# A change to a kernel

A Trainium2 kernel in raw Bass. Each change is traced through the code before it is run; then its result is given, and at the end why.

## The inputs

From the reference program:

~~~python
kernel_name = 'mk_adaln_d2_jaxref_r8_ff32f7'
~~~

The reference program's inputs, by name, type and shape:

~~~text
L0_attn_x: float32 [1, 1024, 512]
L0_attn_Wq: float32 [512, 512]
L0_attn_Wk: float32 [128, 512]
L0_attn_Wv: float32 [128, 512]
L0_attn_Wo: float32 [512, 512]
L0_ffn_gate_w: float32 [512, 8]
L0_ffn_up_w: float32 [512, 1024]
L0_ffn_down_w: float32 [1024, 512]
L0_ffn_fc1_w: float32 [512, 256]
L0_ffn_fc2_w: float32 [256, 512]
L0_ffn_expert_w: float32 [256, 256]
L0_ffn_ln_gamma: float32 [512]
L0_ffn_ln_beta: float32 [512]
L0_c: float32 [1, 512]
L0_wmod: float32 [512, 3072]
L1_attn_w_down: float32 [128, 512]
L1_attn_b_down: float32 [128]
L1_attn_w_up: float32 [512, 128]
L1_attn_b_up: float32 [512]
L1_attn_gate1: float32 []
L1_attn_hy_in_w: float32 [552, 128]
L1_attn_hy_conv_w: float32 [288, 1, 7]
L1_attn_hy_conv_b: float32 [288]
L1_attn_hy_dt_bias: float32 [4]
L1_attn_hy_A_log: float32 [4]
L1_attn_hy_D: float32 [4]
L1_attn_hy_fcD_w: float32 [4, 256]
L1_attn_hy_norm_w: float32 [256]
L1_attn_hy_out_w: float32 [128, 256]
L1_ffn_w1: float32 [1376, 512]
L1_ffn_w3: float32 [1376, 512]
L1_ffn_w2: float32 [512, 1376]
L1_ffn_lora_A1: float32 [16, 512]
L1_ffn_lora_B1: float32 [1376, 16]
L1_ffn_lora_A3: float32 [16, 512]
L1_ffn_lora_B3: float32 [1376, 16]
L1_ffn_lora_A2: float32 [16, 1376]
L1_ffn_lora_B2: float32 [512, 16]
L1_c: float32 [1, 512]
L1_wmod: float32 [512, 3072]
~~~

## The kernel

This version passes the check below. Parts that the changes do not touch are left out, as marked.

~~~python
from contextlib import ExitStack
import concourse.bass as bass
from concourse import mybir
F32 = mybir.dt.float32
F32R = mybir.dt.float32r
BF16 = mybir.dt.bfloat16
ALU = mybir.AluOpType
ACT = mybir.ActivationFunctionType
AXX = mybir.AxisListType.X
P = 128
T = 1024
D = 512
NT = T // P
KC = D // P
HALF = T // 2
NKV, G, DH = 8, 4, 16
KROWS = 6 * DH
# ... lines 18 to 29 left out
HT_W, ACT_W, WR_W = 0, 8192, 8192 + 22528
X_B = SB0 + 4 * AR_WORDS
XN_B = X_B + 16384
RAW_B = XN_B + 8192
FULL_B = RAW_B + 8192
MISC_B = FULL_B + 4096
HT_B = SB0
ACT_B = SB0 + 4 * ACT_W
WR_B = SB0 + 4 * WR_W
# ... lines 39 to 41 left out
        self.at = {}
    def add(self, name):
        assert name not in self.at, name
        self.at[name] = (self.n, 0)
        self.n += 1
# ... lines 47 to 50 left out
    def before(self, name, turn=0):
        base, per = self.at[name]
        return base + turn * per if per else base
class Banks:
    def __init__(self):
        self.count = [0] * 8
        self.at = {}
        self.next = 0
    def add(self, name, bank=None):
        assert name not in self.at, name
        if bank is None:
            bank = self.next
            self.next = (self.next + 1) % 8
        self.at[name] = (bank, self.count[bank], 0)
        self.count[bank] += 1
# ... lines 66 to 76 left out
    def get(self, name, turn=0):
        b, c, per = self.at[name]
        return b, (c + turn * per if per else c)
# ... lines 80 to 90 left out
MIXER_POOL.remove(("ln", 0, 1))
MIXER_POOL.insert(1, ("ln", 0, 1))
W2_PIECES = (HC1 + 1) // 2
# ... lines 94 to 111 stand in the diff
        for c in range(KC):
            banks.add(("aT", hf, c))
    def turned(L, hf):
        for c in range(KC):
            banks.add(("ln", L, hf, c))
# ... lines 117 to 120 left out
    for hf in range(2):
# ... lines 122 to 128 left out
    for hf in range(2):
# ... lines 130 to 136 left out
    for kind, y, hf in MIXER:
# ... lines 138 to 163 left out
    for hf in range(2):
# ... lines 165 to 172 left out
    banks.loop([x for j in range(2) for x in
                [("lora", "L", j), ("lora3", "L", j), ("h1", "L", j, 0), ("h3", "L", j, 0),
                 ("h1", "L", j, 1), ("h3", "L", j, 1)]], HC1 // 2 - 1)
    for k in range(W2_AHEAD):
        banks.add(("lora2", k))
    for hf in range(2):
# ... lines 179 to 209 left out
    for hf in range(2):
# ... lines 211 to 213 left out
    for hf in range(2):
# ... lines 215 to 263 left out
ROUNDS = NT + 1
# ... lines 265 to 282 left out
def adaln_two_blocks(nc, a, out):
    banks, pieces, prods = plan()
    with ExitStack() as ctx:
        cursor = [MISC_B]
        def at(name, shape, dt, offset=None):
            if offset is None:
                offset = cursor[0]
                size = 4 if dt in (F32, F32R) else 2
                for n in shape[1:]:
                    size *= n
                cursor[0] += (size + 31) // 32 * 32
            return nc.alloc_sbuf_tensor_at(name, shape, dt, offset=offset)
        def sem(name):
            return ctx.enter_context(nc.semaphore(name))
# ... lines 297 to 307 left out
        K = 256
        hT = [ar(HT_W, KC, T), ar(HT_W + KC * T, KC, T)]
        x = at("x", [P, NT, D], F32, X_B)
        xnb = at("xnb", [P, 4, D], F32, XN_B)
        raw = at("raw", [P, 2, 1024], F32, RAW_B)
        full = at("full", [P, 2, D], F32, FULL_B)
        Qst = at("Qst", [99, NKV, G, T], BF16, ACT_B)
        Kst = at("Kst", [99, NKV, T], BF16, ACT_B + 65536)
        vtok = at("vtok", [P, NT, P], F32, ACT_B + 81920)
        wq2 = at("wq2", [P, 1024], F32, ACT_B + 81920)
        vr = at("vr", [P, NT, 32], F32, ACT_B + 81920 + 4096)
        mt = at("mt", [32, 2, P], F32, ACT_B + 81920 + 5120)
        mparts = at("mparts", [32, 3, P], BF16, ACT_B + 81920 + 6144)
        maskb = at("maskb", [P, 2, P], BF16, ACT_B + 81920 + 7168)
        Wqkv = [ar(WR_W, KC, 768), ar(WR_W + 3072, KC, 768)]
# ... lines 323 to 328 stand in the diff
        wm0 = at("wm0", [P, KC, 1024], F32, ACT_B)
        wmr = at("wmr", [P, KC, MODW], F32, WR_B)
        att = at("att", [P, NT, D], F32, WR_B + 16 * 1024)
        pr = at("pr", [P, PRING, D], F32, HT_B)
        ot = at("ot", [P, 2, D], F32, HT_B + PRING * 2048)
# ... lines 334 to 336 left out
        lraw = at("lraw", [P, 720], F32, XN_B)
# ... lines 338 to 405 left out
        nm = at("nm", [P, G * NT], F32)
        rec = at("rec", [P, 2, G, 4], F32)
        top = at("top", [P, NT, 8], F32)
        s2 = at("s2", [P, NT], F32)
        ones = at("ones", [P, P], F32)
# ... lines 411 to 418 stand in the diff
        read_b = [sem(f"bank{b}_read") for b in range(8)]
        raw_in = [sem(f"raw{s}_loaded") for s in range(2)]
        piece_done, piece_scaled = sem("piece_split"), sem("piece_scaled")
        x_in = [sem(f"x_half{h}_loaded") for h in range(2)]
# ... lines 423 to 427 left out
        ln_hi, ln_lo_v, ln_lo_g = sem("ln_hi_ready"), sem("ln_lo_by_vector"), sem("ln_lo_by_gpsimd")
        rope_sw, rope_sin, rope_q = sem("rope_swapped"), sem("rope_sin_applied"), sem("rope_done")
# ... lines 430 to 438 stand in the diff
        modrow_out, wmr_in = sem("mod_piece_stored"), sem("mod_weights_loaded")
        t_full, exp_done, pv_done = sem("scoresT_ready"), sem("exp_done"), sem("pv_done")
        vr_ready, o_copied = sem("v_of_head_ready"), sem("ctx_copied")
        lraw_in, lpart_ready, lpart_out, lst_in = (sem("lora_loaded"), sem("lora_parts_ready"),
# ... lines 443 to 462 left out
        def filled(eng, job, turn=0):
            b, n = banks.get(job, turn)
            eng.wait_ge(full_b[b], n + 1)
            return b
        def evacuated(eng, job, turn=0):
            b, n = banks.get(job, turn)
            eng.wait_ge(read_b[b], n + 1)
        def bank_of(eng, job, turn=0):
            b, n = banks.get(job, turn)
            if not (isinstance(n, int) and n == 0):
                eng.wait_ge(read_b[b], n)
            return b
        def piece_slot(name):
            return pieces.at[name][0] % 2
        def raw_loaded(eng, name, turn=0):
            base, per = pieces.at[name]
            eng.wait_ge(raw_in[base % 2], 16 * (base // 2 + 1) + (8 * per * turn if per else 0))
            return base % 2
        def weights(eng, name, turn=0):
            eng.wait_ge(piece_done, pieces.before(name, turn) + 1)
        def turned_chunk(c):
            return full[:, c, :] if c < 2 else xnb[:, c, :]
        def ln_split(eng, L, hf):
            eng.wait_ge(ln_lo_v, 2 * (2 * L + hf) + 2)
            eng.wait_ge(ln_lo_g, 2 * (2 * L + hf) + 2)
        class Chain:
            def __init__(self, eng, s):
                self.eng, self.s, self.n, self.turn = eng, s, 0, None
            def link(self, ins):
                ins.then_inc(self.s, 1)
                self.n += 1
                if self.turn is None:
                    self.eng.wait_ge(self.s, self.n)
                else:
                    self.eng.wait_ge(self.s, self.turn * self.per + self.n)
            def tick(self, ins):
                ins.then_inc(self.s, 1)
# ... lines 500 to 503 left out
                self.turn, self.per, self.at = turn, per, self.n
            def leave(self, turns):
# ... lines 506 to 511 stand in the diff
        block = ctx.enter_context(nc.Block())
        @block.sync
        def _(sp):
            def load_piece(name, src, cols_, turn=0):
                n = pieces.before(name, turn)
                s = piece_slot(name)
                if not (isinstance(n, int) and n < 2):
                    sp.wait_ge(piece_done, n - 1)
                sp.dma_start(raw[:, s, 0:cols_], src).then_inc(raw_in[s], 16)
            sp.dma_start(cols[:, 0:18], a["cols"]).then_inc(c_in, 16)
            for t in range(4):
                sp.dma_start(x[:, t, :], a["x"][t * P:(t + 1) * P, :]).then_inc(x_in[0], 16)
            sp.dma_start(wm0[:, :, :].rearrange("p c n -> p (c n)"), a["wm0"]).then_inc(wm0_in, 16)
            sp.dma_start(ident[:, :], a["ident"]).then_inc(ident_in, 16)
            for k in range(2):
                load_piece(("wqkv", k), a["wqkv"][:, 1024 * k:1024 * (k + 1)], 1024)
            sp.dma_start(wq2[:, :], a["wqkv"][:, 2048:3072]).then_inc(wq2_in, 16)
            for t in range(4, 8):
                sp.dma_start(x[:, t, :], a["x"][t * P:(t + 1) * P, :]).then_inc(x_in[1], 16)
# ... lines 531 to 559 stand in the diff
                    sp.dma_start(Qst[KROWS + q:KROWS + q + 1, bass.ds(h, 1), :, :].rearrange("p n g t -> p (n g t)"),
                                 mparts[:, q, :]).then_inc(mrow_in, 16)
                sp.wait_ge(s_read, slots_before(h, NS + 1) + 1)
                for blk in range(2):
                    sp.dma_start(mscr[blk, bass.ds(h * MODW, MODW)].rearrange("(q n) -> q n", n=MODW // 4),
                                 full[16 * blk:16 * blk + 97:32, 0, 0:MODW // 4]).then_inc(modrow_out, 16)
                if more:
# ... lines 567 to 574 stand in the diff
            sp.wait_ge(modrow_out, 32 * NKV)
            def row(k):
                return mscr[0 if k < 4 else 1, k * D:(k + 1) * D].rearrange("(o n) -> o n", o=1).to_broadcast([P, D])
            def rowin(name):
                return a[name].rearrange("(o n) -> o n", o=1).to_broadcast([P, D])
# ... lines 580 to 591 left out
            sp.wait_ge(s_read, ctx_at(NKV - 1) + 2)
# ... lines 593 to 640 left out
        def _(pe):
            def mm(outp, lhs, rhs, start, stop):
                return nc.tensor.matmul(outp, lhs, rhs, start=start, stop=stop, skip_group_check=True)
            def mm3(outp, lhs, rhs, start, stop):
                mm(outp, lhs[0], rhs[0], start, False)
                mm(outp, lhs[0], rhs[1], False, False)
                return mm(outp, lhs[1], rhs[0], False, stop)
            def hilo(pair, f):
                return f(pair[0]), f(pair[1])
            def ln_turn(L, hf):
                pe.wait_ge(ln_xn, 8 * L + 4 * hf + 4)
                for c in range(KC):
                    b = bank_of(pe, ("ln", L, hf, c))
                    for t in range(4):
                        last = nc.tensor.transpose(ps[:, b, t * P:(t + 1) * P], xnb[:, t, c * P:(c + 1) * P],
                                                   ident[:, :])
                    last.then_inc(full_b[b], 1)
# ... lines 658 to 667 left out
            last.then_inc(full_b[b], 1)
            evacuated(pe, "mod0")
            pe.wait_ge(ident_in, 16)
            b = bank_of(pe, "mod0T")
            for k in range(2):
# ... lines 673 to 697 stand in the diff
                w = width(i, kh)
                before = slots_before(h, s)
                if not isinstance(before, int) or before >= 2:
# ... lines 701 to 738 left out
            def pv_round(n, r):
                if r == 0:
                    pe.wait_ge(vr_ready, n + 1)
# ... lines 742 to 748 left out
                last.then_inc(pv_done, 1)
# ... lines 750 to 756 left out
            def head_body(n, nxt, nxt2, ctx):
                todo = body_steps(nxt, nxt2, ctx)
                for k in range(NTU):
                    t_unit(n, k)
                    if k % 4 == 1:
                        if k > 4:
                            pv_round(n, k // 4 - 1)
                        elif not (isinstance(n, int) and n == 0):
                            pv_round(n - 1, ROUNDS - 1)
# ... lines 766 to 771 stand in the diff
                        elif what == "mod":
# ... lines 773 to 790 stand in the diff
            head_body(NKV - 2, True, False, True)
            head_body(NKV - 1, False, False, True)
            pv_round(NKV - 1, ROUNDS - 1)
            ctx_turn(NKV - 1, ctx_at(NKV - 1))
            pe.wait_ge(s_read, ctx_at(NKV - 1) + 2)
            pe.wait_ge(modc_in, 32)
            b = bank_of(pe, "modT")
            nc.tensor.transpose(ps[:, b, 0:40], full[0:40, 1, 0:P], ident[0:40, 0:40]).then_inc(full_b[b], 1)
            for hf in range(2):
                for c in range(KC):
# ... lines 801 to 803 left out
                    last.then_inc(full_b[b], 1)
            weights(pe, ("wo", 1))
            for t in range(NT):
# ... lines 807 to 813 left out
                last.then_inc(full_b[b], 1)
                if t == 5:
                    ln_turn(1, 0)
            for hf in range(2):
# ... lines 818 to 823 left out
                last.then_inc(full_b[b], 1)
                for m in range(2):
# ... lines 826 to 829 left out
                    last.then_inc(full_b[b], 1)
# ... lines 831 to 878 left out
            def lora(name, c, turn=0):
# ... lines 880 to 886 left out
            for kind, y, hf in MIXER:
                src = mid if y == 0 else hob
# ... lines 889 to 974 left out
            def down(q, c, t):
                b = bank_of(pe, ("down", q, t)) if c == 0 else banks.get(("down", q, t))[0]
                last = mm3(ps[:, b, :], hilo(gT, lambda h: h[:, c, tl(4 * q + t)]), W2[c], c == 0, c == HC1 - 1)
                if c == HC1 - 1:
                    last.then_inc(full_b[b], 1)
# ... lines 980 to 994 left out
        def _(act):
            A = nc.scalar.activation
            chain = Chain(act, act_c)
            def ln_full(L, hf, c, scale, bias):
# ... lines 999 to 1004 left out
                A(turned_chunk(c), ps[:, b, :], ACT.Identity, scale=scale, bias=bias).then_inc(read_b[b], 1)
            def split_hi(job, dst):
                b = filled(act, job)
                A(dst, ps[:, b, :], ACT.Copy).then_inc(sp_hi, 1)
            tok = [slice(0, HALF), slice(HALF, T)]
            act.wait_ge(c_in, 16)
            A(sce[:, :], cols[:, 0:9], ACT.Exp, scale=-1.0).then_inc(c_exp, 1)
            b = filled(act, "mod0")
            A(full[:, 0, 0:256], ps[:, b, 0:256], ACT.Copy).then_inc(read_b[b], 1)
            def wqkv_hi(k):
                if k < 2:
                    src = raw[:, raw_loaded(act, ("wqkv", k)), :]
                else:
                    act.wait_ge(wq2_in, 16)
                    src = wq2[:, :]
                A(Wqkv[0].rearrange("p c n -> p (c n)")[:, 1024 * k:1024 * k + 1024], src, ACT.Copy).then_inc(wq_hi, 1)
            wqkv_hi(0)
            evacuated(act, "mod0T")
            for c in range(2):
                ln_full(0, 0, c, mod0c[:, 4 + c:5 + c], mod0c[:, c:c + 1])
            wqkv_hi(1)
            wqkv_hi(2)
            for c in range(2, KC):
# ... lines 1028 to 1061 stand in the diff
                    act.wait_ge(s_full, ctx_at(n - 1) + 2)
                for b in range(2):
                    A(ot[:, b, :], ps[:, 6 + b, :], ACT.Copy).then_inc(o_copied, 1)
            def head_body(n, first):
                for k in range(NTU):
# ... lines 1067 to 1069 left out
                    if k >= PRING or not first:
                        act.wait_ge(pv_done, n * ROUNDS + (k - PRING) // 4 + 1)
                    A(pr[:, k % PRING, :], ps[:, 4 + k % 2, :], ACT.Exp, scale=float(DH) ** -0.5).then_inc(exp_done, 1)
# ... lines 1073 to 1081 left out
            for hf in range(2):
# ... lines 1083 to 1085 left out
                A(lg[:, tok[hf]], ps[0:NE, b, :], ACT.Copy).then_inc(read_b[b], 1)
                for m in range(2):
                    split_hi(("fc1", hf, m), lat[0][:, m, tok[hf]])
            def relu_unit(i, j, hf):
# ... lines 1090 to 1092 left out
                A(full[:, s, :], ps[:, b, :], ACT.Relu).then_inc(pr_first, 1)
# ... lines 1094 to 1207 left out
        def _(dve):
            V = nc.vector
            chain = Chain(dve, dve_c)
            link = chain.link
# ... lines 1212 to 1214 left out
            def ln_finish(L, hf):
                chain.wait()
                for t in range(4):
                    ins = V.bn_aggr(mv[:, hf, t, :], st[:, t, :])
# ... lines 1219 to 1222 left out
            def ln_norm(L, hf):
# ... lines 1224 to 1226 left out
                for t in range(4):
                    V.tensor_scalar(xnb[:, t, :], x[:, 4 * hf + t, :], mv[:, hf, t, 0:1], rs[:, hf, t:t + 1],
                                    ALU.subtract, ALU.mult).then_inc(ln_xn, 1)
            def ln_hi_(L, hf, between=None):
                for c in range(KC):
                    n = 8 * L + 4 * hf + c
                    if c == 2 and between:
                        between()
                    evacuated(dve, ("ln", L, hf, c))
                    V.tensor_copy(hT[0][:, c, tok[hf]], turned_chunk(c)).then_inc(ln_hi, 1)
                    if c % 2:
                        dve.wait_ge(ln_hi, n + 1)
                        V.tensor_tensor(hT[1][:, c, tok[hf]], turned_chunk(c), hT[0][:, c, tok[hf]].bitcast(F32),
                                        ALU.subtract).then_inc(ln_lo_v, 1)
            def split_lo(order_n, job, hi, dst):
                dve.wait_ge(sp_hi, order_n + 1)
                b = banks.get(job)[0]
                V.tensor_tensor(dst, ps[:, b, :], hi.bitcast(F32), ALU.subtract).then_inc(read_b[b], 1)
# ... lines 1245 to 1253 left out
            link(V.tensor_scalar(sce[:, :], sce[:, :], 1.0, None, ALU.add))
            link(V.reciprocal(sce[:, :], sce[:, :]))
            V.tensor_tensor(sc32[:, :, :, :].rearrange("p k l m -> p l k m"),
                            cols[:, 0:8].rearrange("p (l k) -> p l k", l=2).unsqueeze(3).to_broadcast([P, 2, KC, 16]),
                            sce[:, 0:8].rearrange("p (l k) -> p l k", l=2).unsqueeze(3).to_broadcast([P, 2, KC, 16]),
# ... lines 1259 to 1265 stand in the diff
                V.tensor_tensor(Wqkv[1].rearrange("p c n -> p (c n)")[:, 2048:3072], wq2[:, :],
                                Wqkv[0].rearrange("p c n -> p (c n)")[:, 2048:3072].bitcast(F32),
                                ALU.subtract).then_inc(wq2_done, 1)
            def first_modulation():
                dve.wait_ge(ident_in, 16)
                V.tensor_copy(identb[:, :], ident[:, :]).then_inc(k_ones, 1)
                b = filled(dve, "mod0T")
                cview = ps[:, b, 0:256].rearrange("p (k q m) -> p q k m", k=2, m=32)[:, :, :, 0]
                link(V.tensor_copy(mod0c[:, 0:4].rearrange("p (q k) -> p q k", k=2), cview[:, 0:2, :]))
                V.tensor_scalar(mod0c[:, 4:8].rearrange("p (q k) -> p q k", k=2), cview[:, 2:4, :], 1.0, None, ALU.add)\
                    .then_inc(read_b[b], 1)
            for hf in range(2):
                dve.wait_ge(x_in[hf], 64)
                for t in range(4):
                    ln_stat(hf, t)
                ln_finish(0, hf)
                ln_norm(0, hf)
# ... lines 1283 to 1289 stand in the diff
            link(V.tensor_copy(maskb[:, :, :].rearrange("p a b -> p (a b)"), rq[0][:, 0:2 * P]))
# ... lines 1291 to 1301 stand in the diff
                    V.tensor_tensor(rq[n % 3][:, :], ps[:, b, :], cosb[:, tok[hf]], ALU.mult).then_inc(read_b[b], 1)
                if n:
# ... lines 1304 to 1312 stand in the diff
                slot = s % 2
                w = width(i, kh)
                per = min(heads, 512 // w)
# ... lines 1316 to 1319 left out
            def maxima(h):
# ... lines 1321 to 1326 left out
                V.tensor_scalar(mt[:, 0, :], ps[0:32, 0, 0:P], -1.0, None, ALU.mult).then_inc(s_read, 1)
# ... lines 1328 to 1331 left out
                V.tensor_tensor(mparts[:, 2, :], mt[:, 1, :], mparts[:, 1, :], ALU.subtract).then_inc(mt_parts, 1)
# ... lines 1333 to 1335 left out
                V.tensor_copy(full[:, 0, 0:MODW // 4], ps[:, 2, 0:MODW // 4]).then_inc(s_read, 1)
            def ctx_norm(n):
                for b in range(2):
# ... lines 1339 to 1341 left out
                    V.tensor_tensor(att[:, 4 * b:4 * b + 4, bass.ds(n * G * DH, G * DH)]
                                    .rearrange("p i (g d) -> p g i d", g=G),
                                    v[:, :, :, 0:DH], rec[:, b, :, :].unsqueeze(3).to_broadcast([P, G, 4, DH]),
                                    ALU.mult).then_inc(s_read, 1)
            def head_body(n, nxt, nxt2, ctx):
                for _, what, d, s in body_steps(nxt, nxt2, ctx):
                    if what == "s":
                        s_unit(n + d, s)
                    elif what == "max":
# ... lines 1351 to 1364 stand in the diff
            chain.leave(NKV - 3)
            head_body(NKV - 2, True, False, True)
            dve.wait_ge(ga_in, 16)
# ... lines 1368 to 1374 left out
            V.tensor_scalar(modc[:, 32:36], modc[:, 32:36], 1.0, None, ALU.add).then_inc(read_b[b], 1)
# ... lines 1376 to 1380 left out
            def add_x(job, t, other):
                b = filled(dve, job)
                V.tensor_tensor(x[:, t, :], ps[:, b, :], other, ALU.add).then_inc(read_b[b], 1)
# ... lines 1384 to 1406 left out
            for t in range(NT):
                ins = V.max(top[:, t, :], ps[:, b, NE * t:NE * t + NE])
            ins.then_inc(read_b[b], 1)
# ... lines 1410 to 1599 left out
            def merge2(c):
# ... lines 1601 to 1603 left out
                V.scalar_tensor_tensor(out=r, in0=ps[:, b, :], scalar=2.0, in1=r, op0=ALU.mult, op1=ALU.add)\
                    .then_inc(read_b[b], 1)
                evacuated(dve, ("lora2", c))
                V.tensor_tensor(r, r, gb1[:, :], ALU.mult).then_inc(w2_scaled, 1)
# ... lines 1608 to 1616 left out
        def _(pool):
            chain = Chain(pool, pool_c)
            link = chain.link
            tok = [slice(0, HALF), slice(HALF, T)]
            def tscopy(dst, src):
                return nc.gpsimd.tensor_scalar(dst, src, 1.0, 0.0, ALU.mult, ALU.add)
            def split(name, n, hi, lo, turn=0, loaded=False, last=True, at=0):
# ... lines 1624 to 1629 left out
                ins = nc.gpsimd.tensor_tensor(lo, r, hi.bitcast(F32), ALU.subtract)
                if last:
                    ins.then_inc(piece_done, 1)
            count = nc.gpsimd.alloc_register("count_waited_for")
            def wait_before(sem_, value):
                if isinstance(value, int):
                    pool.wait_ge(sem_, value)
                else:
                    nc.gpsimd.reg_add(count, value, 0)
                    pool.wait_ge(consts, 1)
                    pool.wait_ge(sem_, count)
# ... lines 1641 to 1643 left out
            def ln_lo_(L, hf):
                for c in range(0, KC, 2):
                    n = 8 * L + 4 * hf + c
                    pool.wait_ge(ln_hi, n + 1)
                    nc.gpsimd.tensor_tensor(hT[1][:, c, tok[hf]], turned_chunk(c), hT[0][:, c, tok[hf]].bitcast(F32),
                                            ALU.subtract).then_inc(ln_lo_g, 1)
            wq = [w.rearrange("p c n -> p (c n)") for w in Wqkv]
            def wqkv_lo(k):
                pool.wait_ge(wq_hi, k + 1)
# ... lines 1653 to 1658 stand in the diff
            ln_lo_(0, 0)
# ... lines 1660 to 1694 stand in the diff
                link(nc.gpsimd.tensor_tensor(r, r, gabc[:, :], ALU.mult))
                split(("wo", k), D, Wo[0][:, j, :], Wo[1][:, j, :], loaded=True, last=half == 1, at=D * half)
            split("fc1", 1024, Wf1[0].rearrange("p a b c -> p (a b c)"), Wf1[1].rearrange("p a b c -> p (a b c)"))
            pool.wait_ge(s_read, ctx_at(NKV - 1) + 2)
# ... lines 1699 to 1704 left out
            def up_pieces(turn, j):
# ... lines 1706 to 1714 left out
                nc.gpsimd.tensor_tensor(Wd0[1][:, bass.ds(c, 1), :].rearrange("p o n -> p (o n)"),
                                        raw[:, piece_slot(("down", j)), 0:D],
                                        Wd0[0][:, bass.ds(c, 1), :].rearrange("p o n -> p (o n)").bitcast(F32),
                                        ALU.subtract).then_inc(piece_done, 1)
# ... lines 1719 to 1789 left out
            for c in range(HC1):
                pool.wait_ge(w_hi, HC1 + c + 1)
                ins = nc.gpsimd.tensor_tensor(W2[c][1], raw[:, piece_slot(("w2", c // 2)), D * (c % 2):D * (c % 2) + D],
# ... lines 1793 to 1795 left out
def _rope(np):
# ... lines 1797 to 1799 left out
    lo, hi = 1024 / 4.0, 1024 / 1.0
# ... lines 1801 to 1808 left out
def _layout(np, i):
# ... lines 1810 to 1815 left out
    wq = g("L0_attn_Wq").T.reshape(D, NKV, G, DH).transpose(0, 2, 1, 3).reshape(D, D)
# ... lines 1817 to 1875 left out
~~~

## The check

Each version is built for the chip and then run in the instruction-level simulator with its race detector on. The run must end, and the outputs must be finite and agree with the reference within bounds. A version can fail by a data race, a semaphore race, a deadlock, NaN or inf, wrong values, a read of memory that it has not written, or a refusal by the build. The simulator fills memory that was never written with NaN and refuses most reads of bytes that still belong to an earlier tile.

## Change 1, to the kernel above

~~~diff
--- before.py
+++ after.py
@@ -94,18 +94,17 @@
 W2_AHEAD = 4
 def plan():
     banks, pieces, prods = Banks(), Order(), Order()
-    banks.add("mod0")
-    banks.add("mod0T")
+    banks.add("mod0", bank=0)
+    banks.add("mod0T", bank=1)
     for c in range(KC):
-        banks.add(("ln", 0, 0, c))
-    for hf in range(2):
-        for m in range(6):
-            banks.add(("qkv", hf, m))
-            if (hf, m) == (0, 0):
-                for c in range(KC):
-                    banks.add(("ln", 0, 1, c))
-    for hf in range(2):
-        banks.add(("vT", hf))
+        banks.add(("ln", 0, 0, c), bank=2 + c)
+    banks.add(("k", 0), bank=6)
+    for c in range(KC):
+        banks.add(("ln", 0, 1, c), bank=c)
+    for name, b in ((("q", 0, 0), 7), (("k", 1), 4), (("q", 0, 1), 5), (("v", 0), 6), (("v", 1), 7),
+                    (("q", 1, 0), 4), (("q", 1, 1), 5), (("vT", 0), 6), (("vT", 1), 7), (("q", 2, 0), 4),
+                    (("q", 2, 1), 5), (("q", 3, 0), 6), (("q", 3, 1), 7)):
+        banks.add(name, bank=b)
     banks.attn = list(banks.count)
     banks.add("modT")
     for hf in range(2):
@@ -323,6 +322,10 @@
         cosb = at("cosb", [P, T], F32, WR_B + 24 * 1024)
         sinb = at("sinb", [P, T], F32, WR_B + 28 * 1024)
         rsw = at("rsw", [P, 2, HALF], F32, WR_B + 32 * 1024)
+        qraw = [raw[:, 0, :], raw[:, 1, :], at("qraw3", [P, T], F32, XN_B)[:, :]]
+        qsw = [at(f"qsw{k}", [P, T], F32, b)[:, :] for k, b in ((1, WR_B + 32 * 1024), (2, XN_B + 4096), (3, HT_B + 28 * 1024))]
+        qacc = at("qacc", [P, T], F32, WR_B + 36 * 1024)
+        qparts = at("qparts", [P, 3, T], BF16, WR_B + 40 * 1024)
         rq = [at(f"rq{k}", [P, HALF], F32, WR_B + b * 1024) for k, b in enumerate((36, 38, 46))]
         parts = [at(f"parts{k}", [P, 3, HALF], BF16, b)
                  for k, b in enumerate((WR_B + 40 * 1024, WR_B + 43 * 1024, XN_B))]
@@ -411,8 +414,9 @@
         assert cursor[0] <= 229344, cursor[0]
         C_C, C_G, C_BD, C_CW, C_CB, C_D, C_NW = 0, 8, 9, 10, 12, 14, 16
         ps = ctx.enter_context(nc.psum_tensor("ps", [P, 8, 512], F32))
-        qscr = nc.dram_tensor("q_parts", (3, DH, NKV, G, T), BF16, kind="Internal").ap()
-        kscr = nc.dram_tensor("k_parts", (3, DH, NKV, T), BF16, kind="Internal").ap()
+        qscr = nc.dram_tensor("q_parts", (NKV // 2, 3, P, T), BF16, kind="Internal").ap()
+        kscr = nc.dram_tensor("k_parts", (3, P, T), BF16, kind="Internal").ap()
+        swscr = nc.dram_tensor("q_swap", (3, NKV, 4, DH // 2, T), F32, kind="Internal").ap()
         lscr = nc.dram_tensor("lora_parts", (3, R * 5760), BF16, kind="Internal").ap()
         mscr = nc.dram_tensor("mod_rows", (2, 8 * MODW), F32, kind="Internal").ap()
         full_b = [sem(f"bank{b}_full") for b in range(8)]
@@ -430,9 +434,13 @@
         part_h, part_r, part_m, part_l = (sem(f"part_{n}_ready") for n in "hrml")
         part_out = [sem(f"parts{s}_stored") for s in range(3)]
         v_ones = sem("v_ones_ready")
+        q_raw, part_q = sem("later_queries_copied"), sem("later_query_parts_ready")
+        sw_out = [sem(f"queries{c}_out_for_swap") for c in range(1, NKV // 2)]
+        sw_in = [sem(f"queries{c}_swapped") for c in range(1, NKV // 2)]
+        q_out, k_in = sem("later_query_parts_out"), sem("key_stack_loaded")
+        q_in = [sem(f"query_stacks{c}_loaded") for c in range(NKV // 2)]
         wq_hi, wq2_in, wq2_done = (sem("qkv_weights_hi_ready"), sem("qkv_weights_2_loaded"),
                                    sem("qkv_weights_2_split"))
-        stack_in = [sem(f"stacks_of_heads{k}_loaded") for k in range(2)]
         k_ones = sem("k_ones_ready")
         s_full, s_read = sem("score_unit_ready"), sem("score_unit_read")
         nm_ready, mt_parts, mrow_in = sem("row_maxima_ready"), sem("max_parts_ready"), sem("max_rows_loaded")
@@ -506,6 +514,7 @@
                 assert self.n - self.at == self.per, (self.n - self.at, self.per)
                 self.n = self.at + turns * self.per
                 self.turn = None
+        Q_PARTS, K_PARTS = (0, 0, 0, 1, 1, 2), (0, 1, 2, 0, 1, 0)
         Q_ROWS = ((0, 3), (1, 2), (2, 1))
         K_ROWS = (3, 2, 1)
         assert sum(n for _, n in Q_ROWS) == sum(K_ROWS) == 6
@@ -531,29 +540,48 @@
             sp.dma_start(cosb[:, :], a["cos"]).then_inc(trig_in, 16)
             sp.dma_start(sinb[:, :], a["sin"]).then_inc(trig_in, 16)
             sp.dma_start(rq[0][:, 0:2 * P], a["mask"]).then_inc(mask_in, 16)
-            for n in range(10):
-                hf, m = divmod(n, 5)
-                sp.wait_ge(part_l, n + 1)
-                tok = slice(hf * HALF, (hf + 1) * HALF)
-                for q in range(3):
-                    src = parts[n % 3][:, q, :]
-                    if m < 4:
-                        dst = qscr[q, :, :, m, tok].rearrange("d n t -> n d t")
+            tok = [slice(0, HALF), slice(HALF, T)]
+            def load_keys(hf):
+                for r, part in enumerate(K_PARTS):
+                    sp.dma_start(Kst[DH * r:DH * (r + 1), :, tok[hf]],
+                                 kscr[part, :, tok[hf]].rearrange("(n d) t -> d n t", d=DH)).then_inc(k_in, 16)
+            def load_queries(c, tok_):
+                for r, part in enumerate(Q_PARTS):
+                    sp.dma_start(Qst[DH * r:DH * (r + 1), 2 * c:2 * c + 2, :, tok_].rearrange("d n g t -> d (n g) t"),
+                                 qscr[c, part, :, tok_].rearrange("(m d) t -> d m t", d=DH)).then_inc(q_in[c], 16)
+            for n in range(5):
+                if n < 4:
+                    sp.wait_ge(part_l, n + 1)
+                    scr = kscr[:, :, tok[n // 2]] if n % 2 == 0 else qscr[0, :, :, tok[n // 2]]
+                    sp.dma_start(scr.rearrange("q p t -> p q t"), parts[n % 3][:, :, :]).then_inc(part_out[n % 3], 16)
+                if n:
+                    hf = (n - 1) // 2
+                    sp.wait_ge(part_out[(n - 1) % 3], 16 * ((n - 1) // 3 + 1))
+                    if n % 2:
+                        load_keys(hf)
                     else:
-                        dst = kscr[q, :, :, tok].rearrange("d n t -> n d t")
-                    sp.dma_start(dst, src).then_inc(part_out[n % 3], 16)
-            for s in range(3):
-                sp.wait_ge(part_out[s], 48 * (4 if s == 0 else 3))
-            for k, (n0, n1) in enumerate(((0, 2), (2, NKV))):
-                r = 0
-                for n in K_ROWS:
-                    sp.dma_start(Kst[DH * r:DH * (r + n), n0:n1, :], kscr[0:n, :, n0:n1, :].rearrange("q d n t -> (q d) n t"))\
-                        .then_inc(stack_in[k], 16)
-                    r += n
-            sp.dma_start(lraw[:, :], a["lora"]).then_inc(lraw_in, 16)
-            b, n = banks.get(("qkv", 1, 5))
-            sp.wait_ge(full_b[b], n + 1)
+                        load_queries(0, tok[hf])
+            def swap_out(c):
+                sp.wait_ge(q_raw, 2 * c)
+                for k in range(2):
+                    sp.dma_start(swscr[c - 1, :, 2 * k:2 * k + 2, :, :].rearrange("a s d t -> a (s d) t"), qraw[c - 1])\
+                        .then_inc(sw_out[c - 1], 16)
+            def swap_in(c):
+                sp.wait_ge(sw_out[c - 1], 32)
+                if c == 3:
+                    filled(sp, ("q", 3, 1))
+                sp.dma_start(qsw[c - 1], swscr[c - 1, :, 1:3, :, :].rearrange("a s d t -> a (s d) t")).then_inc(sw_in[c - 1], 16)
+            def later_queries(c):
+                sp.wait_ge(part_q, c)
+                sp.dma_start(qscr[c, :, :, :].rearrange("q p t -> p q t"), qparts[:, :, :]).then_inc(q_out, 16)
+                sp.wait_ge(q_out, 16 * c)
+                load_queries(c, slice(0, T))
+            for c in range(1, 4):
+                swap_out(c)
+                swap_in(c)
+            filled(sp, ("q", 3, 1))
             sp.dma_start(wmr[:, :, :].rearrange("p c n -> p (c n)"), a["wmr"][0]).then_inc(wmr_in, 16)
+            later_queries(1)
             def head_dmas(h, more):
                 sp.wait_ge(mt_parts, h + 1)
                 for q in range(3):
@@ -567,8 +595,11 @@
                     sp.wait_ge(s_full, slots_before(h, NS + 1) + 1)
                     sp.dma_start(wmr[:, :, :].rearrange("p c n -> p (c n)"),
                                  a["wmr"][bass.ds(h + 1, 1)].rearrange("o p n -> (o p) n")).then_inc(wmr_in, 16)
-            for h in range(2):
-                head_dmas(h, True)
+            head_dmas(0, True)
+            later_queries(2)
+            head_dmas(1, True)
+            later_queries(3)
+            sp.dma_start(lraw[:, :], a["lora"]).then_inc(lraw_in, 16)
             with sp.Fori(0, NKV - 3) as k:
                 head_dmas(k + 2, True)
             head_dmas(NKV - 1, False)
@@ -673,25 +704,42 @@
                 last = nc.tensor.transpose(ps[:, b, k * P:(k + 1) * P], full[:, 0, k * P:(k + 1) * P], ident[:, :])
             last.then_inc(full_b[b], 1)
             ln_turn(0, 0)
-            for hf in range(2):
-                ln_split(pe, 0, hf)
-                for m in range(6):
-                    if hf == 0 and m == 0:
-                        weights(pe, ("wqkv", 1))
-                        pe.wait_ge(wq2_done, 1)
-                    b = bank_of(pe, ("qkv", hf, m))
-                    for kc in range(KC):
-                        last = mm3(ps[:, b, :], hilo(Wqkv, lambda w: w[:, kc, m * P:(m + 1) * P]),
-                                   hilo(hT, lambda h: h[:, kc, tok[hf]]), kc == 0, kc == KC - 1)
-                    last.then_inc(full_b[b], 1)
-                    if (hf, m) == (0, 0):
-                        ln_turn(0, 1)
-            for hf in range(2):
-                evacuated(pe, ("qkv", hf, 5))
+            def project(name, hf, cols_):
+                b = bank_of(pe, name)
+                for kc in range(KC):
+                    last = mm3(ps[:, b, :], hilo(Wqkv, lambda w: cols_(w[:, kc, :])),
+                               hilo(hT, lambda h: h[:, kc, tok[hf]]), kc == 0, kc == KC - 1)
+                last.then_inc(full_b[b], 1)
+            def keys(hf):
+                project(("k", hf), hf, lambda w: w[:, D:D + P])
+            def values(hf):
+                project(("v", hf), hf, lambda w: w[:, D + P:D + 2 * P])
+            def queries(c, hf):
+                project(("q", c, hf), hf,
+                        lambda w: w[:, 0:D].rearrange("p (g n d) -> p n g d", g=G, n=NKV)[:, 2 * c:2 * c + 2, :, :])
+            def values_turn(hf):
+                evacuated(pe, ("v", hf))
                 b = bank_of(pe, ("vT", hf))
                 for t in range(4):
                     last = nc.tensor.transpose(ps[:, b, tl(t)], full[:, hf, tl(t)], ident[:, :])
                 last.then_inc(full_b[b], 1)
+            ln_split(pe, 0, 0)
+            weights(pe, ("wqkv", 1))
+            pe.wait_ge(wq2_done, 1)
+            keys(0)
+            ln_turn(0, 1)
+            queries(0, 0)
+            ln_split(pe, 0, 1)
+            keys(1)
+            queries(0, 1)
+            for hf in range(2):
+                values(hf)
+            for hf in range(2):
+                queries(1, hf)
+            for hf in range(2):
+                values_turn(hf)
+            for hf in range(2):
+                queries(2, hf)
             def s_unit(h, s):
                 slot = s % 2
                 i, g0, heads, kh = SUNITS[s]
@@ -766,6 +814,12 @@
                     while todo and (todo[0][0] <= k or k == NTU - 1):
                         _, what, d, s = todo.pop(0)
                         if what == "s":
+                            if d == 2 and s == 0:
+                                if isinstance(n, int) and n == 0:
+                                    pe.wait_ge(q_in[1], 96)
+                                else:
+                                    pe.wait_ge(q_in[2], 96)
+                                    pe.wait_ge(q_in[3], 96)
                             s_unit(n + d, s)
                         elif what == "max":
                             max_turn(n + d)
@@ -773,18 +827,21 @@
                             mod_step(n + d)
                         else:
                             ctx_turn(n - 1, ctx_at(n - 1))
-            for b in range(8):
-                if banks.attn[b]:
-                    pe.wait_ge(read_b[b], banks.attn[b])
-            pe.wait_ge(k_ones, 3)
-            pe.wait_ge(stack_in[0], 16 * 6)
+            for b in range(4):
+                pe.wait_ge(read_b[b], banks.attn[b])
+            pe.wait_ge(k_ones, 2)
+            pe.wait_ge(k_in, 2 * 96)
+            pe.wait_ge(q_in[0], 2 * 96)
             for s in range(NS):
                 s_unit(0, s)
+                if s in (3, 6):
+                    queries(3, s // 6)
             max_turn(0)
             mod_step(0)
             for s in range(AHEAD):
                 s_unit(1, s)
-            pe.wait_ge(stack_in[1], 16 * 6)
+            for b in range(4, 8):
+                pe.wait_ge(read_b[b], banks.attn[b])
             head_body(0, True, True, False)
             with pe.Fori(0, NKV - 3) as k:
                 head_body(k + 1, True, True, True)
@@ -1028,34 +1085,38 @@
                 ln_full(0, 0, c, mod0c[:, 4 + c:5 + c], mod0c[:, c:c + 1])
             for c in range(KC):
                 ln_full(0, 1, c, mod0c[:, 4 + c:5 + c], mod0c[:, c:c + 1])
-            for n in range(11):
+            def values_out(hf):
+                b = filled(act, ("v", hf))
+                if hf == 0:
+                    ln_split(act, 0, 1)
+                A(full[:, hf, :], ps[:, b, :], ACT.Copy).then_inc(read_b[b], 1)
+            def queries_out(c, hf):
+                b = filled(act, ("q", c, hf))
+                if c == 3:
+                    act.wait_ge(part_out[2], 16)
+                A(qraw[c - 1][:, tok[hf]], ps[:, b, :], ACT.Copy).then_inc(read_b[b], 1)
+                evacuated(act, ("q", c, hf))
+                nc.scalar.sem_inc(q_raw, 1)
+            for n in range(5):
                 if n:
                     act.wait_ge(part_r, n)
                     A(parts[(n - 1) % 3][:, 1, :], rq[(n - 1) % 3][:, :], ACT.Copy).then_inc(part_m, 1)
-                if n < 10:
+                if n < 4:
                     act.wait_ge(rope_q, n + 1)
                     if n >= 3:
-                        act.wait_ge(part_out[n % 3], 48 * (n // 3))
+                        act.wait_ge(part_out[n % 3], 16)
                     A(parts[n % 3][:, 0, :], rq[n % 3][:, :], ACT.Copy).then_inc(part_h, 1)
-                if n % 5 == 4:
-                    hf = n // 5
-                    b = filled(act, ("qkv", hf, 5))
-                    if hf == 0:
-                        ln_split(act, 0, 1)
-                    A(full[:, hf, :], ps[:, b, :], ACT.Copy).then_inc(read_b[b], 1)
-            for s in range(3):
-                act.wait_ge(part_out[s], 48 * (4 if s == 0 else 3))
-            for k, (n0, n1) in enumerate(((0, 2), (2, NKV))):
-                r = 0
-                for part, n in Q_ROWS:
-                    src = qscr[part, :, n0:n1, :, :].rearrange("d n g t -> d (n g t)")
-                    act.dma_start(Qst[DH * r:DH * (r + n), n0:n1, :, :].rearrange("p n g t -> p (n g t)"),
-                                  src.unsqueeze(0).to_broadcast([n, DH, (n1 - n0) * G * T])).then_inc(stack_in[k], 16)
-                    r += n
+                if n in (2, 3):
+                    values_out(n - 2)
+            for hf in range(2):
+                queries_out(1, hf)
             for hf in range(2):
                 b = filled(act, ("vT", hf))
                 A(vtok[:, 4 * hf:4 * hf + 4, :].rearrange("p t n -> p (t n)"), ps[:, b, :], ACT.Copy)\
                     .then_inc(read_b[b], 1)
+            for c in (2, 3):
+                for hf in range(2):
+                    queries_out(c, hf)
             def copy_ctx(n):
                 act.wait_ge(pv_done, n * ROUNDS + ROUNDS)
                 if not (isinstance(n, int) and n == 0):
@@ -1259,7 +1320,6 @@
                             ALU.mult).then_inc(c_silu, 1)
             V.tensor_scalar(alf[:, 0:1], sce[:, 8:9], 1.0, None, ALU.add).then_inc(consts, 1)
             V.tensor_scalar(alf[:, 1:2], sce[:, 8:9], -1.0, 1.0, ALU.mult, ALU.add).then_inc(consts, 1)
-            V.memset(Kst[KROWS:KROWS + 3, 0:3, :], 1.0).then_inc(k_ones, 1)
             dve.wait_ge(consts, 4)
             def wq2_lo():
                 dve.wait_ge(wq_hi, 3)
@@ -1283,7 +1343,6 @@
                 if hf:
                     break
                 V.memset(vr[:, :, 16:32], 1.0).then_inc(v_ones, 1)
-                V.memset(Kst[KROWS:KROWS + 3, 3:NKV, :], 1.0).then_inc(k_ones, 1)
                 first_modulation()
                 ln_hi_(0, 0, wq2_lo)
             dve.wait_ge(mask_in, 16)
@@ -1291,11 +1350,12 @@
             ln_hi_(0, 1)
             dve.wait_ge(trig_in, 32)
             swap = [p ^ 8 for p in range(32)]
-            for n in range(11):
-                hf, m = divmod(n, 5)
+            for n in range(5):
+                hf = n // 2
                 s = n % 2
-                if n < 10:
-                    b = filled(dve, ("qkv", hf, m))
+                job = ("q", 0, hf) if n % 2 else ("k", hf)
+                if n < 4:
+                    b = filled(dve, job)
                     V.stream_shuffle(rsw[:, s, :], ps[:, b, :], swap).then_inc(rope_sw, 1)
                     if n >= 3:
                         dve.wait_ge(part_l, n - 2)
@@ -1304,9 +1364,9 @@
                     dve.wait_ge(part_h, n)
                     V.tensor_tensor(rq[(n - 1) % 3][:, :], rq[(n - 1) % 3][:, :], parts[(n - 1) % 3][:, 0, :], ALU.subtract)\
                         .then_inc(part_r, 1)
-                if n < 10:
+                if n < 4:
                     dve.wait_ge(rope_sin, n + 1)
-                    evacuated(dve, ("qkv", hf, m))
+                    evacuated(dve, job)
                     V.tensor_tensor(rq[n % 3][:, :], rq[n % 3][:, :], rsw[:, s, :], ALU.add).then_inc(rope_q, 1)
             def s_unit(h, s):
                 i, g0, heads, kh = SUNITS[s]
@@ -1351,14 +1411,15 @@
                         maxima(n + d)
                     elif what == "ctx":
                         ctx_norm(n - 1)
-            evacuated(dve, ("vT", 1))
             dve.wait_ge(maxp_init, 1)
             for s in range(NS):
                 s_unit(0, s)
+            evacuated(dve, ("vT", 1))
             maxima(0)
             for s in range(AHEAD):
                 s_unit(1, s)
             head_body(0, True, True, False)
+            dve.wait_ge(part_q, 3)
             with dve.Fori(0, NKV - 3) as k:
                 chain.enter(k, 5)
                 head_body(k + 1, True, True, True)
@@ -1653,6 +1714,7 @@
                 cols_ = slice(1024 * k, 1024 * k + 1024)
                 nc.gpsimd.tensor_tensor(wq[1][:, cols_], raw[:, piece_slot(("wqkv", k)), :], wq[0][:, cols_].bitcast(F32),
                                         ALU.subtract).then_inc(piece_done, 1)
+            nc.gpsimd.memset(Kst[KROWS:KROWS + 3, :, :], 1.0).then_inc(k_ones, 1)
             rstd(0, 0)
             wqkv_lo(0)
             wqkv_lo(1)
@@ -1660,35 +1722,58 @@
             rstd(0, 1)
             ln_lo_(0, 1)
             pool.wait_ge(trig_in, 32)
-            for n in range(11):
-                if n < 10:
+            for n in range(5):
+                if n < 4:
                     pool.wait_ge(rope_sw, n + 1)
-                    nc.gpsimd.tensor_tensor(rsw[:, n % 2, :], rsw[:, n % 2, :], sinb[:, tok[n // 5]], ALU.mult)\
+                    nc.gpsimd.tensor_tensor(rsw[:, n % 2, :], rsw[:, n % 2, :], sinb[:, tok[n // 2]], ALU.mult)\
                         .then_inc(rope_sin, 1)
                 if n:
                     pool.wait_ge(part_m, n)
                     nc.gpsimd.tensor_tensor(parts[(n - 1) % 3][:, 2, :], rq[(n - 1) % 3][:, :], parts[(n - 1) % 3][:, 1, :],
                                             ALU.subtract).then_inc(part_l, 1)
+            def rope_queries(c):
+                if c == 1:
+                    pool.wait_ge(part_out[0], 32)
+                    pool.wait_ge(part_out[1], 16)
+                else:
+                    pool.wait_ge(q_out, 16 * (c - 1))
+                pool.wait_ge(q_raw, 2 * c)
+                link(nc.gpsimd.tensor_tensor(qacc[:, :], qraw[c - 1], cosb[:, :], ALU.mult))
+                pool.wait_ge(sw_in[c - 1], 16)
+                link(nc.gpsimd.tensor_tensor(qsw[c - 1], qsw[c - 1], sinb[:, :], ALU.mult))
+                link(nc.gpsimd.tensor_tensor(qacc[:, :], qacc[:, :], qsw[c - 1], ALU.add))
+                for k in range(2):
+                    link(tscopy(qparts[:, k, :], qacc[:, :]))
+                    rest_ = nc.gpsimd.tensor_tensor(qacc[:, :] if k == 0 else qparts[:, 2, :], qacc[:, :], qparts[:, k, :],
+                                                    ALU.subtract)
+                    if k == 0:
+                        link(rest_)
+                rest_.then_inc(part_q, 1)
+            def head_v(n):
+                if not (isinstance(n, int) and n == 0):
+                    wait_before(pv_done, n * ROUNDS)
+                nc.gpsimd.tensor_copy(vr[:, :, 0:DH], vtok[:, :, bass.ds(n * DH, DH)]).then_inc(vr_ready, 1)
+            rope_queries(1)
+            evacuated(pool, ("vT", 0))
+            evacuated(pool, ("vT", 1))
+            pool.wait_ge(v_ones, 1)
+            head_v(0)
+            rope_queries(2)
+            rope_queries(3)
+            head_v(1)
             pool.wait_ge(lraw_in, 16)
             link(tscopy(lpart[:, 0, :], lraw[:, :]))
             link(nc.gpsimd.tensor_tensor(lraw[:, :], lraw[:, :], lpart[:, 0, :], ALU.subtract))
             link(tscopy(lpart[:, 1, :], lraw[:, :]))
             nc.gpsimd.tensor_tensor(lpart[:, 2, :], lraw[:, :], lpart[:, 1, :], ALU.subtract).then_inc(lpart_ready, 1)
-            evacuated(pool, ("vT", 0))
-            evacuated(pool, ("vT", 1))
-            pool.wait_ge(v_ones, 1)
-            def head_v(n):
-                if not (isinstance(n, int) and n == 0):
-                    wait_before(pv_done, n * ROUNDS)
-                nc.gpsimd.tensor_copy(vr[:, :, 0:DH], vtok[:, :, bass.ds(n * DH, DH)]).then_inc(vr_ready, 1)
-            with pool.Fori(0, NKV - 1) as n:
-                head_v(n)
+            with pool.Fori(0, NKV - 3) as n:
+                head_v(n + 2)
             head_v(NKV - 1)
             for j in range(KC):
                 k, half = divmod(j, 2)
                 if j == 0:
                     pool.wait_ge(ga_ready, 1)
-                    pool.wait_ge(part_l, 10)
+                    pool.wait_ge(q_in[3], 96)
                 if half == 0:
                     raw_loaded(pool, ("wo", k))
                 r = raw[:, piece_slot(("wo", k)), D * half:D * half + D]
~~~

### Trace

1. The diff in order.
- `plan()`: fixed banks for mod0, ln, k, q, v, vT.
- Aliases: qraw and qsw over raw, XN_B, WR_B+32K and HT_B+28K; qacc at WR_B+36K; qparts at WR_B+40K.
- DRAM: new shapes for qscr and kscr; new swscr.
- Semaphores: q_raw, part_q, sw_out, sw_in, q_out, k_in, q_in; stack_in goes.
- SP: four stored parts, the swap through DRAM, three later query groups, a later lraw load.
- PE: reordered projections, with queries(3) between score units.
- ACT: queries_out. DVE: four rope turns and moved waits. Pool: the Kst memset, rope_queries, a split head_v loop.

2. Banks. Bank 4 holds ln(0,0,2), k1, q10, q20. Bank 5 holds ln(0,0,3), q01, q11, q21. Bank 6 holds k0, v0, vT0, q30. Bank 7 holds q00, v1, vT1, q31. Banks 0 to 3 hold mod0, mod0T, ln(0,0,0..1) and ln(0,1,c). The PE order is k0, ln(0,1), q00, k1, q01, v0, v1, q10, q11, vT0, vT1, q20, q21, q30, q31, which matches the add order in every bank. Each job increments full_b and read_b once. The old plan added 24 jobs, so `next` returned to 0. It now stays at 0, so modT keeps bank 0.

3. Can queries(3) meet score units in PSUM? The printed attention reads use banks 0 and 2 for maxima and mod, `4 + k % 2` for t units and `6 + b` for ctx. PE waits on banks 0 to 3 before s_unit and on banks 4 to 7 before head_body(0). `banks.attn` already counts q30 and q31. The slot lines of s_unit are left out; nothing printed puts score slots above bank 3.

4. Layout of q. Old columns are g*128 + n*16 + d. The new view `"p (g n d) -> p n g d"` sliced to two heads gives 2*4*16 = 128 columns, hence output row (n,g,d). cosb and sinb served the same 16-row period before. load_queries reads `"(m d) t -> d m t"` with m = 4n+g, matching Qst's `"(n g)"`. Q_PARTS 0,0,0,1,1,2 and K_PARTS 0,1,2,0,1,0 equal the expansion of Q_ROWS and K_ROWS.

5. Swap. swap_out writes halves h0,h1 at s=0,1 and again at s=2,3. Reading `1:3` gives h1,h0, the p^8 swap. Both writes count 16 on sw_out and the read waits for 32. The three c slices are disjoint.

6. Rope turns n=0..3. parts slots are 0,1,2,0. At n=3 ACT waits `part_out[n % 3]` >= 16, the store of n=0. The second store starts only at part_l 4, so it cannot fill that count. SP at n=4 waits part_out[0] >= 32. k_in gets 2*6*16 = 192, as does q_in[0]; PE waits for both totals. q_in[1..3] get 96 each.

7. Who still owns qacc and qparts? They cover rq0, rq1, parts0 and parts1. rope_queries(1) waits 32 on part_out[0] and 16 on part_out[1], which implies part_l 4 and all earlier readers. Groups 2 and 3 wait q_out 16 and 32 before qparts changes. Dependent Pool steps are linked.

8. raw slots. ACT's q10 copy follows PE's `weights(pe, ("wqkv", 1))`, so both raw pieces are split. qsw1 covers rsw; SP has passed part_l 4, which follows the last rsw add. qsw2 covers xnb chunks 2 and 3; swap_in(2) follows q21, hence ln_split(0,1). qraw3 covers parts2; ACT waits part_out[2] >= 16.

9. qsw3 covers HT bytes 28K to 32K, chunk 3 of hT[1]. swap_in(3) waits on `filled(sp, ("q", 3, 1))`, full_b[7] >= 4, the last hT read. Could pr or ot reach it? The PRING definition is left out. pr plus ot starts at HT_B and Qst at HT_B+32K, so PRING is at most 14; `(k - PRING) // 4` in the pv wait suits 12, which ends ot at 28K. No printed line shows an overlap.

10. Could att destroy the trig tables? att spans WR_B+16K to 32K, which is cosb and sinb. Pool reads them through rope_queries(3). The first ctx_norm is in head_body(1), and `dve.wait_ge(part_q, 3)` stands before that loop. Because part_q 3 comes from the last Pool op of group 3, the table reads are over.

11. Does that wait close a cycle? part_q 3 needs q_out 32, hence later_queries(2), hence head_dmas(0). That needs max and mod of head 0, which PE and DVE finish before head_body(0). PE in head_body(0) needs q_in[1], issued before head_dmas(0). In head_body(1) PE needs q_in[3], behind head_dmas(1), whose max and mod belong to head_body(0). pv_round(0) needs head_v(0), placed before rope_queries(2). head_v(1) waits pv_done ROUNDS, reached at k=1 of head_body(1). lraw is issued after later_queries(3), so head_v(2) is reachable.

12. ACT order. Loop turns 2 and 3 end with values_out(0) and values_out(1), then come q10, q11, vT0, vT1, q20 to q31. PE fills in that order. `nc.scalar.sem_inc(q_raw, 1)` is a sequencer operation, and the Trainium skill's PSUM page says those do not signal completion of earlier engine work. The `evacuated` just before it waits for the copy's own increment, so the count is sound.

13. The vT wait on DVE moves behind s_unit(0,*). The write to full that it protects is in maxima, still after the wait. The Kst memset moves to Pool; SBUF is legal there. k_ones now totals one from identb plus one from Pool, matching the 2.

14. lraw overwrites qraw3 only after part_q 3 and sw_out[2] 32. wmr overwrites Wqkv after q31 is full. Wo waits q_in[3] 96. The head_v loop gives 0, 1, 2..6, 7. Semaphores grow by 12 net; the total is left out.

15. No fault follows from the printed lines. The riskiest new access is Pool's late read of cosb and sinb against att, closed by `dve.wait_ge(part_q, 3)`; next is qsw3 in HT, closed at its start by the q31 wait. A pass is forecast, with residual doubt on the omitted aliases.

Verdict before the run: it passes the check (chance of passing: 80 in 100).

### Result

The version was refused by the build.

~~~text
AssertionError: matmul: the stationary operand (lhsT) lowers to [[43008, 128], [16, 2], [128, 4], [1, 16]], which must be a [K, M] pattern with exactly one free dimension (got 4 dims including the partition dim); slice or rearrange lhsT so its free dims merge (the compiler back end: "RHS AP can only have one free dimension")
  line 718, in queries: project(("q", c, hf), hf,
  line 710, in project: last = mm3(ps[:, b, :], hilo(Wqkv, lambda w: cols_(w[:, kc, :])),
  line 676, in mm3: mm(outp, lhs[0], rhs[0], start, False)
  line 674, in mm: return nc.tensor.matmul(outp, lhs, rhs, start=start, stop=stop, skip_group_check=True)
~~~

## Trying a fix

The message shows that `matmul` refuses a stationary operand with more than one free dimension. In `queries`, the view `"p (g n d) -> p n g d"` cut to heads `2 * c:2 * c + 2` gives [16, 2], [128, 4], [1, 16] after the partition entry. Query columns are stored as g*128 + n*16 + d, so neither the n and g pair nor the g and d pair merges. Step 4 checked the count 2*4*16 = 128 but not the form. A repair must supply 128 equally spaced columns whose output rows still run (n, g, d). `_layout` makes the g-first order with `transpose(0, 2, 1, 3)`; without it a column is n*64 + g*16 + d, and group c is the slice `P * c:P * (c + 1)`. No on-chip copy is needed. The slices in `keys` and `values` are already plain.

~~~diff
--- before.py
+++ after.py
@@ -717,5 +717,5 @@
             def queries(c, hf):
                 project(("q", c, hf), hf,
-                        lambda w: w[:, 0:D].rearrange("p (g n d) -> p n g d", g=G, n=NKV)[:, 2 * c:2 * c + 2, :, :])
+        lambda w: w[:, P * c:P * (c + 1)])
             def values_turn(hf):
                 evacuated(pe, ("v", hf))
@@ -1899,5 +1899,5 @@
         return c(w.reshape(-1, P, w.shape[1]).transpose(1, 0, 2)).reshape(P, -1)
     d["x"] = g("L0_attn_x").reshape(T, D)
-    wq = g("L0_attn_Wq").T.reshape(D, NKV, G, DH).transpose(0, 2, 1, 3).reshape(D, D)
+    wq = g("L0_attn_Wq").T.reshape(D, D)
     d["wqkv"] = chunks(np.concatenate([wq, g("L0_attn_Wk").T, g("L0_attn_Wv").T], axis=1))
     d["wo"] = chunks(g("L0_attn_Wo").T)
~~~

Each query operand becomes one contiguous run of 128 columns, and its rows keep the (n, g, d) order that `load_queries` and `Qst` expect. The sixteen-row groups, the swap and the table period stay as they are, and no buffer or semaphore count moves. The risk is a left-out use of `wq` that relies on the old column order, or a fault later in the build or the run that this refusal hid, such as an alias or a wait in the new swap path. Chance of passing: 73 in 100.

The patched version failed with a data race.

~~~text
RaceCondition: Serialization hazard (Pool instruction with Q7 core 0 writing SBUF partitions 96-111 then Pool instruction with Q7 core 6 writing SBUF partitions 96-111): the earlier instruction is Pool instruction #5 and engine Pool is only synchronized with Pool instructions through #4 when the current instruction issues; two Q7 cores both reading, or both writing, the same 16 SBUF partitions at the same time can corrupt data and hang the Pool engine (seen on trn2 hardware). Make the Pool engine wait for the earlier instruction's completion before it issues the current one.
Earlier instruction:
I-6326 :  PL Memset out=[dt.bfloat16@Kst_55_set+786432:[[8192, 3], [1, 8192]]] mode=Const constant=16256  update:S[k_ones_ready]++1
Current instruction:
[cut]
~~~

### A second try, on top of the first

The first fault is gone: the build accepts the query slices, and a race that the refusal hid now shows. The memset of `Kst[KROWS:KROWS + 3, :, :]` starts at partition 96, since `KROWS` is 6 * 16. Q7 cores are counted from that start, so core 0 takes partitions 96-111, which core 6 serves in an instruction over all 128. The memset is Pool instruction #5, and Pool is synchronized only through #4 when the next writer issues; that instruction is cut from the message, and likely lies in `rstd(0, 0)` or `wqkv_lo(0)`. The change set this off by moving the memset from DVE. Pool must wait for its completion. Waiting for `k_ones` at 2 there would deadlock, because DVE's increment follows `ln_norm(0, 0)`, which likely needs `rstd(0, 0)`; at 1, either increment would satisfy it. A semaphore of its own serves Pool and PE.

~~~diff
--- before.py
+++ after.py
@@ -443,4 +443,5 @@
                                    sem("qkv_weights_2_split"))
         k_ones = sem("k_ones_ready")
+        key_ones = sem("key_ones_ready")
         s_full, s_read = sem("score_unit_ready"), sem("score_unit_read")
         nm_ready, mt_parts, mrow_in = sem("row_maxima_ready"), sem("max_parts_ready"), sem("max_rows_loaded")
@@ -830,5 +831,6 @@
             for b in range(4):
                 pe.wait_ge(read_b[b], banks.attn[b])
-            pe.wait_ge(k_ones, 2)
+            pe.wait_ge(k_ones, 1)
+            pe.wait_ge(key_ones, 1)
             pe.wait_ge(k_in, 2 * 96)
             pe.wait_ge(q_in[0], 2 * 96)
@@ -1715,5 +1717,6 @@
                 nc.gpsimd.tensor_tensor(wq[1][:, cols_], raw[:, piece_slot(("wqkv", k)), :], wq[0][:, cols_].bitcast(F32),
                                         ALU.subtract).then_inc(piece_done, 1)
-            nc.gpsimd.memset(Kst[KROWS:KROWS + 3, :, :], 1.0).then_inc(k_ones, 1)
+            nc.gpsimd.memset(Kst[KROWS:KROWS + 3, :, :], 1.0).then_inc(key_ones, 1)
+            pool.wait_ge(key_ones, 1)
             rstd(0, 0)
             wqkv_lo(0)
~~~

The wait right after the memset completes instruction #5 before any later Pool instruction can reach partitions 96-111 through core 6. The memset itself was already synchronized through #4. `k_ones` keeps one increment, from the `identb` copy, and PE waits for both semaphores, so nothing closes a cycle. The new risks are one more semaphore and a left-out wait on `k_ones` above 1. A race further on in the swap or alias path may still be hidden. Chance of passing: 72 in 100.

The patched version passed the check.

The pass confirms both mends: a query operand is a plain slice, and Pool waits for the memset before its next instruction. It does not test the first mend alone or show a chip run. The patch cures both faults and keeps the swap path, giving up only Pool's overlap behind that memset and the old `wq` column order. Placing the next instruction in `rstd(0, 0)` or `wqkv_lo(0)` was a guess at left-out lines. The second try also said that a wait for `k_ones` at 1 could be met by either increment. That does not fit its own deadlock argument: if DVE's increment needs `rstd(0, 0)`, it is ordered after a Pool wait that stands before `rstd(0, 0)`, so only the memset's increment can meet that wait. The separate semaphore is sound, but on that reading it was not needed. The message gives what Pool is synchronized with when the later instruction issues, so it does not show that the memset itself was already synchronized through #4.

## Why change 1 failed

The first rule is that a matmul's stationary operand must have exactly one free dimension; it comes from the refusal itself. The old `w[:, kc, m * P:(m + 1) * P]` kept it by being one contiguous run, and so do `keys` and `values`.

The second fault has its own rule. In a Pool compute instruction the Q7 cores are counted from the operand's start partition, so an instruction that starts above partition 0 gives its partitions to other cores than a full one does. Before the change the two memsets of `Kst` ran on DVE, which has no Q7 cores, and the printed Pool instructions around that place work on all 128 partitions.

On a chip. The build refuses this version, so no program exists and nothing reaches a chip.

The trace in hindsight. Step 4 went wrong. It confirmed the operand's count and row order and took that as legality, without writing the strides of the view it quoted. The new form was a new kind of stationary operand and needed its own check, which no other step made for PE.

Step 13 missed the second fault. It found the `Kst` memset legal on Pool because SBUF is legal there, and its `k_ones` total is right, but it did not ask which Q7 core writes the partitions from 96 on, or what orders the next Pool instruction behind it.

Step 10 has a harmless slip: it calls WR_B+16K to 32K cosb and sinb, but the tables fill only 24K to 32K, and 16K to 24K is the end of `Wqkv[1]`.

Step 15 is false where it says that no fault follows from the printed lines: the strides of the query view and the memset's start at partition 96 can both be read there. It ranked ordering risks of the swap path, for a version that could not be built. The patched version passes with those waits unchanged, so the check finds no fault in them.

To carry over. When a change replaces a contiguous slice of a matmul's lhsT by a rearranged and sliced view, write its step and count pairs and check that the free dimensions merge into one; the right element count and order do not show this. When an instruction that starts above partition 0 moves to Pool, count its Q7 cores from that start and look for a wait before the next Pool instruction on the same partitions.
